# A change to a kernel

A Trainium2 kernel in raw Bass. Each change is traced through the code before it is run; then its result is given, and at the end why.

## The inputs

From the reference program:

~~~python
kernel_name = 'mk_adj_preln_d2_adj_r2_81eb5b'
_drawn_inputs = setup_inputs
def setup_inputs(seed: int=0):
    np.random.seed(seed)
    _w = jnp.asarray
    def _rec_inputs():
        import jax
        import jax.numpy as jnp
        _gk = jax.random.key(seed)
        x = -0.0005207 + 1.001 * jax.random.normal(jax.random.fold_in(_gk, 1), (8192, 128), jnp.float32)
        _w = (1.0 + jnp.arange(8192, dtype=jnp.float32)) ** (-0.5)
        _w = _w / _w.mean()
        _pij = jnp.clip(0.000488281 * _w[:, None] * _w[None, :], 0.0, 1.0)
        _a = jax.random.uniform(jax.random.fold_in(_gk, 2), (8192, 8192)) < _pij
        adj = _a.astype(jnp.int32)
        return (x, adj)
    x, adj = _rec_inputs()
    def _L0_gnn_setup():
        import jax, jax.numpy as jnp
        import numpy as np
        N = 4096
        D_IN = 128
        D_OUT = 128
        NEG_INF = -9000000000000000.0
        key = jax.random.key(seed)
        k1, k2, k3, k4 = jax.random.split(key, 4)
        node_features = jax.random.normal(k1, (N, D_IN), dtype=jnp.float32)
        adjacency_matrix = jax.random.randint(k2, (N, N), 0, 2, dtype=jnp.int32)
        W = jax.random.normal(k3, (D_OUT, D_IN), dtype=jnp.float32) / np.sqrt(D_IN)
        b_W = jnp.zeros((D_OUT,), dtype=jnp.float32)
        a_vec = jax.random.normal(k4, (2 * D_OUT,), dtype=jnp.float32) / np.sqrt(2 * D_OUT)
        b_a = jnp.zeros((1,), dtype=jnp.float32)
        return {'node_features': node_features, 'adjacency_matrix': adjacency_matrix, 'W': W, 'b_W': b_W, 'a_vec': a_vec, 'b_a': b_a}
    _L0_gnn_all = _L0_gnn_setup()
    _L0_gnn_in = {k: v for k, v in _L0_gnn_all.items() if k in ('W', 'b_W', 'a_vec', 'b_a')}
    del _L0_gnn_all
    def _L1_gnn_setup():
        import jax, jax.numpy as jnp
        import numpy as np
        N, F_IN, F_OUT = (4096, 128, 128)
        ALPHA = 0.2
        NEG = -9000000000000000.0
        key = jax.random.key(seed)
        k1, k2, k3, k4, k5 = jax.random.split(key, 5)
        h = jax.random.normal(k1, (N, F_IN), dtype=jnp.float32)
        adj = jax.random.randint(k2, (N, N), 0, 2, dtype=jnp.int32)
        W_w = jax.random.normal(k3, (F_IN, F_OUT), dtype=jnp.float32) / np.sqrt(F_IN)
        W_b = jax.random.normal(k4, (F_OUT,), dtype=jnp.float32) * 0.01
        a = jax.random.normal(k5, (2 * F_OUT, 1), dtype=jnp.float32) / np.sqrt(2 * F_OUT)
        return {'h': h, 'adj': adj, 'W_w': W_w, 'W_b': W_b, 'a': a}
    _L1_gnn_all = _L1_gnn_setup()
    _L1_gnn_in = {k: v for k, v in _L1_gnn_all.items() if k in ('W_w', 'W_b', 'a')}
    del _L1_gnn_all
    return {'x': x, 'adj': adj, 'L0_gnn_W': _L0_gnn_in['W'], 'L0_gnn_b_W': _L0_gnn_in['b_W'], 'L0_gnn_a_vec': _L0_gnn_in['a_vec'], 'L0_gnn_b_a': _L0_gnn_in['b_a'], 'L1_gnn_W_w': _L1_gnn_in['W_w'], 'L1_gnn_W_b': _L1_gnn_in['W_b'], 'L1_gnn_a': _L1_gnn_in['a']}
def setup_inputs(seed=0):
    import zlib
    import numpy as np
    out = dict(_drawn_inputs(seed))
    spreads = {'L0_gnn_b_W': (0.0, 0.1)}
    factors = {'L1_gnn_W_b': 6.954}
    for name, (base, spread) in spreads.items():
        noise = np.random.default_rng([zlib.crc32(name.encode()), seed]).standard_normal(out[name].shape)
        drawn = base * np.exp(spread * noise) if base else spread * noise
        out[name] = jnp.asarray(drawn.astype(out[name].dtype))
    for name, factor in factors.items():
        out[name] = (out[name] * factor).astype(out[name].dtype)
    return out
~~~

## The kernel

This version passes the check below. Parts that the changes do not touch are left out, as marked.

~~~python
import concourse.bass as bass
from concourse import mybir
from contextlib import ExitStack
import math
NODES = 8192
DIM = 128
LAYERS = 2
EPS = 1e-5
TILE = 128
TILES = NODES // TILE
QUADS = 4
QROWS = 32
SPAN = NODES // QUADS
RGROUPS = TILE // QROWS
BYTES = 4
BLOCKS = SPAN // (QROWS * BYTES)
CHUNKS = BLOCKS * BYTES
# ... lines 18 to 21 left out
ROW = 2 * PART
KAPPA = 4.0
LEAK = 0.2
NO_EDGE = 9e15
MAX_T, MAX_S, MAX_W, MAX_B, MIN_W = 4.0, 32.0, 1.0, 128.0, 2.0 ** -6
LIMITS = [MAX_W, MAX_B, MAX_S, MAX_T]
EDGE_WORD = 0x20202020
LOW_Z_WORD = [0x10101010, 0x02020202]
SHIFT_G1 = [0, 3]
SHIFT_G2 = [1, 4]
# ... lines 32 to 37 stand in the diff
class Tile:
    def __init__(self, k, u=None, step=2):
        self.k, self.u, self.step = k, u, step
        self.p, self.p4 = k % 2, k % 4
        self.t = k if u is None else step * u + k
        self.n = k // 2 if u is None else step // 2 * u + k // 2
        self.n4 = k // 4 if u is None else u + k // 4
    def plus(self, d):
        return Tile(self.k + d, self.u, self.step)
    @property
    def exists(self):
        return self.u is not None or 0 <= self.k < TILES
# ... lines 50 to 60 stand in the diff
        body(Tile(k))
def gat_kernel(nc, x, adj, w_0, b_w_0, a_vec_0, b_a_0, w_1, b_w_1, a_1, out):
    F32, F16, I8, I32, U32, FP8 = (mybir.dt.float32, mybir.dt.float16, mybir.dt.int8, mybir.dt.int32,
                                   mybir.dt.uint32, mybir.dt.float8e4)
    ALU, ACT, AX = mybir.AluOpType, mybir.ActivationFunctionType, mybir.AxisListType
    ds = bass.ds
    mask_dram = nc.dram_tensor("mask_bytes", (TILES // 2, 128, NODES), I8, kind="Internal").ap()
    rows_dram = [nc.dram_tensor(f"node_rows_{l}", (TILES, TILE, 2 * ROW), F16, kind="Internal").ap() for l in range(LAYERS)]
    st_dram = [nc.dram_tensor(f"neg_s_and_t_{l}", (2, NODES), F32, kind="Internal").ap() for l in range(LAYERS)]
    x1_dram = nc.dram_tensor("x_after_layer_0", (NODES, DIM), F32, kind="Internal").ap()
    with ExitStack() as ctx:
        def sb(name, shape, dt):
            return ctx.enter_context(nc.sbuf_tensor(name, shape, dt))
        def ps(name):
            return ctx.enter_context(nc.psum_tensor(name, [128, 512], F32))
        def sem(name):
            return ctx.enter_context(nc.semaphore(name))
        adj_sb = sb("adj_sb", [128, RGROUPS, SPAN], I32)
        sign_a = sb("sign_a", [128, 2, NODES], I8)
        sign_z = sb("sign_z", [128, 2, NODES], I8)
        pair_a = sb("pair_a", [128, NODES], I8)
# ... lines 82 to 92 stand in the diff
        h_sum = sb("h_sum", [128, DIM], F32)
        h_mean = sb("h_mean", [128, DIM], F32)
        part_a = sb("part_a", [128, 2, ROW], F32)
        part_ac = sb("part_ac", [128, 2, ROW], F32)
        joined = sb("joined", [128, 2, PART], F32)
        empty = sb("empty", [128, 2, 1], F32)
        den = sb("den", [128, 2, 1], F32)
        rden = sb("rden", [128, 2, 1], F32)
# ... lines 101 to 112 left out
        ident = sb("ident", [128, 128], F32)
# ... lines 114 to 121 left out
        id_and_a = [sb(f"id_and_a_{l}", [128, EXT], F32) for l in range(LAYERS)]
        w_ext = [sb(f"w_ext_{l}", [128, EXT], F32) for l in range(LAYERS)]
        bias = [sb(f"bias_{l}", [128, EXT], F32) for l in range(LAYERS)]
        n_limits = len(LIMITS)
        largest = sb("largest", [128, LAYERS * n_limits], F32)
        limit_row = sb("limit_row", [128, LAYERS * n_limits], F32)
        broken = sb("broken", [128, LAYERS * (n_limits + 1)], F32)
        verdict = sb("verdict", [128, 2], F32)
# ... lines 130 to 138 stand in the diff
        cast_done = sem("cast_done")
        packed, pair_stored, pair_loaded = sem("packed"), sem("pair_stored"), sem("pair_loaded")
        class LayerSems:
            def __init__(self, l):
                self.zsign_act, self.zsign_dve = sem(f"zsign_act_{l}"), sem(f"zsign_dve_{l}")
                self.edge_bits, self.turned = sem(f"edge_bits_{l}"), sem(f"turned_{l}")
                self.g1_ready, self.g_ready = sem(f"g1_ready_{l}"), sem(f"g_ready_{l}")
                self.tile_summed = sem(f"tile_summed_{l}")
                self.part_a, self.part_ac, self.fin = sem(f"part_a_{l}"), sem(f"part_ac_{l}"), sem(f"fin_{l}")
                self.x_old = [sem(f"x_old_{l}_{p}") for p in range(2)]
                self.x_stored = [sem(f"x_stored_{l}_{p}") for p in range(2)]
                self.stats, self.mean_var = sem(f"stats_{l}"), sem(f"mean_var_{l}")
                self.centred, self.var_eps, self.rstd = sem(f"centred_{l}"), sem(f"var_eps_{l}"), sem(f"rstd_{l}")
                self.turned_ps, self.centred_t = sem(f"turned_ps_{l}"), sem(f"centred_t_{l}")
                self.h_raw, self.ext = sem(f"h_raw_{l}"), sem(f"ext_{l}")
                self.h_sum, self.h_mean, self.st_kept = sem(f"h_sum_{l}"), sem(f"h_mean_{l}"), sem(f"st_kept_{l}")
# ... lines 155 to 162 stand in the diff
        broken_known, broken_counted, path_known = sem("broken_known"), sem("broken_counted"), sem("path_known")
        limits = sem("limits")
        x_src = [x, x1_dram]
        x_dst = [x1_dram, out]
        def row_slot(l, T):
            return (T.p4, T.n4) if l == 0 else (T.p, T.n)
        FIN = 6
        def x_of(l, T):
# ... lines 171 to 174 left out
        def _(sp):
            def load_adj(T, r):
                for a in range(QUADS):
                    sp.nop(nofuse=True)
                    sp.dma_start(adj_sb[QROWS * a:QROWS * (a + 1), r, :],
                                 adj[ds(T.t * TILE + QROWS * r, QROWS), SPAN * a:SPAN * (a + 1)]) \
                      .then_inc(adj_loaded[r], 16)
            def load_x_old(l, T):
                if T.u is not None or T.k >= 2:
                    sp.wait_ge(S[l].fin, FIN * (T.t - 1))
                sp.nop(nofuse=True)
                sp.dma_start(x_old[:, T.p, :], x_src[l][ds(T.t * TILE, TILE), :]).then_inc(S[l].x_old[T.p], 16)
            def store_x_new(l, T):
                sp.wait_ge(S[l].fin, FIN * (T.t + 1))
                sp.nop(nofuse=True)
                sp.dma_start(x_dst[l][ds(T.t * TILE, TILE), :], x_new[:, T.p, :]).then_inc(S[l].x_stored[T.p], 16)
            def store_rows(l, T):
                sp.wait_ge(S[l].low, T.t + 1)
                sp.nop(nofuse=True)
# ... lines 194 to 212 stand in the diff
                sp.dma_start(dst.rearrange("p (b k) r -> p b (k r)", k=BYTES),
                             src.rearrange("b (j k) r -> j b (k r)", k=BYTES)).then_inc(S[l].rows_loaded[g], 16)
# ... lines 215 to 221 stand in the diff
                sp.dma_start(a_raw[1][:], a_1.rearrange("(c p) o -> p (c o)", p=DIM)).then_inc(weights_loaded, 16)
                sp.dma_start(b_raw[0][:], b_w_0.rearrange("(p o) -> p o", o=1)).then_inc(weights_loaded, 16)
                sp.dma_start(b_raw[1][:], b_w_1.rearrange("(p o) -> p o", o=1)).then_inc(weights_loaded, 16)
                sp.dma_start(b_a_sb[:], b_a_0.partition_broadcast(128)).then_inc(weights_loaded, 16)
            for g in range(1, TILES // first):
                sp.dma_start(x_all[:, first * g:first * (g + 1), :], x_tiles[:, first * g:first * (g + 1), :]).then_inc(x_rest, 16)
            for r in range(RGROUPS):
                load_adj(Tile(0), r)
            def load_quadrant(a):
                for p in range(4):
                    sp.wait_ge(S[0].rows_stored[p], 16 * BLOCKS // 4 * (a + 1))
                for g in range(VGROUPS):
                    load_rows(0, a, g)
            for a in range(QUADS):
                for k in range(BLOCKS * a, BLOCKS * a + NODE_STEP):
                    store_rows(0, Tile(k))
                if a:
                    load_quadrant(a - 1)
# ... lines 240 to 246 stand in the diff
            def store_pair(T):
                sp.wait_ge(packed, T.t + 1)
                sp.nop(nofuse=True)
                sp.dma_start(mask_dram[ds(T.n, 1), :, :].rearrange("o p c -> p (o c)"), pair_a[:]).then_inc(pair_stored, 16)
            def load_pair(T):
                T.wait_before(sp, S[1].edge_bits, 1)
                sp.nop(nofuse=True)
                sp.dma_start(pair_a[:], mask_dram[ds(T.n, 1), :, :].rearrange("o p c -> p (o c)")).then_inc(pair_loaded, 16)
            def layer_0_tile(T):
                if T.plus(1).exists:
                    for r in range(RGROUPS):
                        sp.wait_ge(cast_done, RGROUPS * T.t + r + 1)
# ... lines 259 to 266 left out
            sweep(sp, layer_0_tile)
            load_x_old(0, Tile(TILES - 1))
            def reload_rows(g):
                for a in range(QUADS):
                    if (a, g) != (QUADS - 1, VGROUPS - 1):
# ... lines 272 to 280 left out
            store_pair(Tile(TILES - 1))
            sp.wait_ge(pair_stored, 16 * TILES // 2)
            load_pair(Tile(0))
            for g in range(1, VGROUPS - 1):
                sp.wait_ge(rows_free, g + 1)
                reload_rows(g)
            sp.wait_ge(S[0].tile_summed, TILES)
            reload_rows(VGROUPS - 1)
# ... lines 289 to 295 stand in the diff
            for p in range(2):
                sp.wait_ge(S[0].x_stored[p], 16 * TILES // 2)
            load_x_old(1, Tile(0))
            load_x_old(1, Tile(1))
            def layer_1_tile(T):
                if T.p == 1 and T.plus(1).exists:
                    load_pair(T.plus(1))
                if T.plus(-2).exists:
                    store_x_new(1, T.plus(-2))
                    load_x_old(1, T)
            for k in range(HEAD):
                layer_1_tile(Tile(k))
            with sp.Fori(HEAD // 2, TAIL // 2) as u:
# ... lines 309 to 313 left out
            store_x_new(1, Tile(TILES - 1))
            for p in range(2):
                sp.wait_ge(S[1].x_stored[p], 16 * TILES // 2)
        @block.gpsimd
        def _(pool):
            pool.memset(minus_half[:], -0.5).then_inc(ident_ready, 1)
            pool.memset(averager[:], 1.0 / NODES).then_inc(ident_ready, 1)
            pool.memset(ident[:], 0.0).then_inc(ident_ready, 1)
# ... lines 322 to 327 stand in the diff
                T.wait_before(pool, S[l].ext, 2)
                pool.nop(nofuse=True)
                pool.tensor_tensor(rstd[:, T.p, :], var_eps[:, T.p, :], minus_half[:], ALU.pow).then_inc(S[l].rstd, 1)
            def node_rest(l, T):
                pool.wait_ge(S[l].ext, T.t + 1)
                if T.u is None and T.k == 0:
                    if l:
                        pool.wait_ge(S[0].h_mean, 1)
# ... lines 336 to 346 left out
                if T.u is not None or used:
                    pool.wait_ge(S[l].rows_stored[slot], 16 * used)
                pool.nop(nofuse=True)
                pool.tensor_scalar(row_parts[:, slot, ROW:ROW + PART], ext[:, T.p, 0:PART], b_and_d[:, T.p, 1:2], 1.0,
                                   ALU.mult, ALU.mult).then_inc(S[l].high_d, 1)
            for l in range(LAYERS):
                if l:
                    pool.wait_ge(S[0].nat_ps, 1)
# ... lines 355 to 360 stand in the diff
                    if rest.exists:
                        node_rest(l, rest)
                sweep(pool, body, trail=1 - l, step=[NODE_STEP, 2][l])
        @block.tensor
        def _(pe):
            pe.wait_ge(weights_loaded, 7 * 16)
            pe.wait_ge(ident_ready, 4)
            for l in range(LAYERS):
                pe.transpose(ps_t[l][:, 0:128], w_raw[l][:], ident[:]).then_inc(setup_pe, 1)
            pe.wait_ge(setup_dve, LAYERS)
            w_oi = [w_raw[0], w_tr[1]]
            for l in range(LAYERS):
                pe.matmul(ps_h[:, 8 * l:8 * l + 5], w_oi[l][:], id_and_a[l][:, DIM:EXT], start=True, stop=True) \
                  .then_inc(setup_pe, 1)
                pe.matmul(acc[0][l][:, 0:EXT], b_wide[l][:], id_and_a[l][:], start=True, stop=True).then_inc(setup_pe, 1)
            pe.wait_ge(setup_dve, LAYERS + 1)
            def turn(l, T):
                pe.wait_ge(S[l].centred, T.t + 1)
                T.wait_before(pe, S[l].centred_t, 2)
                pe.transpose(ps_t[T.p][:, 0:DIM], centred[:, T.p, :], ident[:]).then_inc(S[l].turned_ps, 1)
            def project(l, T):
                pe.wait_ge(S[l].centred_t, T.t + 1)
                T.wait_before(pe, S[l].ext, 1)
                pe.matmul(ps_h[:, 0:EXT], centred_t[:, T.p, :], w_ext[l][:], start=True, stop=True).then_inc(S[l].h_raw, 1)
            def close_nodes(l):
# ... lines 386 to 391 stand in the diff
                if T.u is None and T.k == 0:
                    turn(0, T)
                    turn(0, T.plus(1))
                project(0, T)
                if T.plus(2).exists:
                    turn(0, T.plus(2))
            sweep(pe, first_nodes, step=NODE_STEP)
            close_nodes(0)
            turn_at, project_at = 8, 24
            for l in range(LAYERS):
                def tile(T):
                    pe.wait_ge(S[l].g_ready, T.t + 1)
                    T.wait_before(pe, S[l].part_a, 2)
                    T.wait_before(pe, S[l].part_ac, 2)
                    pe.nop(nofuse=True)
                    stationary = [m[:, T.p, :].bitcast(FP8).rearrange("p (b i k) -> p b k i", b=BLOCKS, k=BYTES)
                                  for m in (g1, g2)]
                    for c in range(CHUNKS):
                        if T.u is None and T.k == 0 and c % (CHUNKS // VGROUPS) == 0:
                            pe.wait_ge(S[l].rows_loaded[c // (CHUNKS // VGROUPS)], 16 * QUADS)
                        for s in range(2):
                            mm = pe.matmul(acc[T.p][s][:, 0:ROW], stationary[s][:, c // BYTES, c % BYTES, :],
                                           node_rows[:, c, ROW * s:ROW * (s + 1)],
                                           start=(c == 0), stop=(c == CHUNKS - 1), skip_group_check=True)
                        if l == 0 and T.u is None and T.k == TILES - 1 and c % (CHUNKS // VGROUPS) == CHUNKS // VGROUPS - 1 \
                                and c < CHUNKS - 1:
                            mm.then_inc(rows_free, 1)
                        if l == 0 and T.plus(-2).exists:
                            if c == turn_at:
                                turn(1, T.plus(-2))
                            if c == project_at:
                                project(1, T.plus(-2))
# ... lines 424 to 434 stand in the diff
                        turn(1, Tile(k))
                        project(1, Tile(k))
                    close_nodes(1)
        @block.scalar
        def _(act):
            def node_copy(l, T):
                act.wait_ge(S[l].turned_ps, T.t + 1)
                T.wait_before(act, S[l].h_raw, 2)
                nc.scalar.copy(centred_t[:, T.p, :], ps_t[T.p][:, 0:DIM]).then_inc(S[l].centred_t, 1)
            def node_high(l, T):
# ... lines 445 to 449 left out
                if T.u is not None or used:
# ... lines 451 to 458 left out
            def cast(T, r):
                if r == 0 and (T.u is not None or T.k >= 2):
                    act.wait_ge(S[0].edge_bits, T.t - 1)
                    act.wait_ge(packed, T.t - 1)
                act.wait_ge(adj_loaded[r], 16 * QUADS * (T.t + 1))
                nc.scalar.activation(sign_a[:, T.p, SPAN * r:SPAN * (r + 1)], adj_sb[:, r, :], ACT.Sign, scale=-1.0) \
                  .then_inc(cast_done, 1)
            def z_sign(l, T, r):
                if r == 0:
                    T.wait_before(act, S[l].turned, 2)
                nc.scalar.activation(sign_z[:, T.p, SPAN * r:SPAN * (r + 1)], t_row[:], ACT.Sign, scale=-1.0,
                                     bias=neg_s[:, ds(RGROUPS * T.t + r, 1)]).then_inc(S[l].zsign_act, 1)
            def part_one(l, T):
                act.wait_ge(S[l].tile_summed, T.t + 1)
# ... lines 473 to 478 stand in the diff
                    act.wait_ge(S[l - 1].part_ac, TILES)
                    act.wait_ge(S[l - 1].part_a, TILES)
                nc.scalar.activation(coef_a[:], nat[:, 0:TILES], ACT.Exp, scale=-1.0).then_inc(S[l].coefs, 1)
                nc.scalar.activation(coef_c[:], nat[:, 0:TILES], ACT.Exp, scale=-LEAK).then_inc(S[l].coefs, 1)
            def first_nodes(T):
                if T.u is None and T.k == 0:
                    node_copy(0, T)
                if T.plus(1).exists:
                    node_copy(0, T.plus(1))
                node_high(0, T)
                if T.u is None and T.k >= TILES - RGROUPS:
                    cast(Tile(0), T.k - (TILES - RGROUPS))
            sweep(act, first_nodes, step=NODE_STEP)
# ... lines 492 to 499 stand in the diff
            cast(Tile(1), 2)
            cast(Tile(1), 3)
            for r in range(2):
                z_sign(0, Tile(1), r)
            def layer_0_tile(T):
                before, done, ahead = T.plus(-2), T.plus(-1), T.plus(2)
                if done.exists:
# ... lines 507 to 511 left out
                if ahead.exists:
                    z_sign(0, ahead, 0)
                    cast(ahead, 1)
                    z_sign(0, ahead, 1)
                    cast(ahead, 2)
                if before.exists:
                    node_high(1, before)
                if ahead.exists:
# ... lines 520 to 527 stand in the diff
                for r in range(2):
                    z_sign(1, Tile(k), r)
            def layer_1_tile(T):
                if T.plus(-1).exists:
                    part_one(1, T.plus(-1))
                if T.plus(2).exists:
                    for r in range(2):
                        z_sign(1, T.plus(2), r)
            sweep(act, layer_1_tile, trail=1)
        @block.vector
        def _(dve):
# ... lines 539 to 564 left out
            dve.wait_ge(weights_loaded, 7 * 16)
            dve.wait_ge(ident_ready, 4)
            steps = sem("setup_steps")
# ... lines 568 to 573 left out
            for l in range(LAYERS):
                ia = id_and_a[l]
                step(nc.vector.tensor_copy(ia[:, 0:DIM], ident[:]))
# ... lines 577 to 581 left out
                step(nc.vector.tensor_scalar(b_wide[l][:], ident[:], 0.0, b_raw[l][:, 0:1], ALU.mult, ALU.add))
            settle()
            for l in range(LAYERS):
                dve.wait_ge(setup_pe, l + 1)
                nc.vector.tensor_copy(w_tr[l][:], ps_t[l][:, 0:128]).then_inc(setup_dve, 1)
# ... lines 587 to 590 left out
            for l in range(LAYERS):
                step(nc.vector.tensor_copy(w_ext[l][:, DIM:EXT], ps_h[:, 8 * l:8 * l + 5]))
                step(nc.vector.tensor_copy(bias[l][:], acc[0][l][:, 0:EXT]))
# ... lines 594 to 620 left out
            def z_sign(l, T, r):
                if T.u is None and T.k < 2 and l:
                    dve.wait_ge(S[l - 1].turned, TILES)
                T.wait_before(dve, S[l].turned, 2)
                nc.vector.tensor_scalar(sign_z[:, T.p, SPAN * r:SPAN * (r + 1)], t_row[:],
                                        neg_s[:, ds(RGROUPS * T.t + r, 1)], -1.0, ALU.is_gt, ALU.mult) \
                  .then_inc(S[l].zsign_dve, 1)
            def mask_bits(l, T):
                if l == 0:
                    dve.wait_ge(cast_done, RGROUPS * (T.t + 1))
# ... lines 631 to 634 left out
                dve.wait_ge(S[l].zsign_act, 2 * (T.t + 1))
                dve.wait_ge(S[l].zsign_dve, 2 * (T.t + 1))
                bits = sign_z[:, T.p, :].bitcast(U32)
                nc.vector.scalar_tensor_tensor(out=bits, in0=bits, scalar=LOW_Z_WORD[T.p], in1=edges,
                                               op0=ALU.bitwise_xor, op1=ALU.bitwise_and).then_inc(S[l].edge_bits, 1)
            def pack(T):
                edges, pair = sign_a[:, T.p, :].bitcast(U32), pair_a[:].bitcast(U32)
                if T.p == 0:
                    if T.u is not None or T.k:
# ... lines 644 to 649 left out
            def turn_bits(l, T):
                dve.wait_ge(S[l].edge_bits, T.t + 1)
                if T.u is None and T.k < 2 and l:
                    dve.wait_ge(S[l - 1].tile_summed, TILES)
                T.wait_before(dve, S[l].tile_summed, 2)
                nc.vector.transpose(g2[:, T.p, :].bitcast(U32).rearrange("p (b r i) -> p r b i", r=RGROUPS, i=QROWS),
                                    sign_z[:, T.p, :].bitcast(U32).rearrange("p (r b i) -> p r b i", r=RGROUPS, i=QROWS)) \
                  .then_inc(S[l].turned, 1)
            def split_g1(l, T):
                dve.wait_ge(S[l].turned, T.t + 1)
# ... lines 660 to 667 left out
            def finish_weigh(l, T):
                dve.wait_ge(S[l].part_a, T.t + 1)
                dve.wait_ge(S[l].tile_summed, T.t + 1)
                nc.vector.scalar_tensor_tensor(out=part_ac[:, T.p, :], in0=acc[T.p][1][:, 0:ROW], scalar=coef_c[:, ds(T.t, 1)],
                                               in1=part_a[:, T.p, :], op0=ALU.mult, op1=ALU.add).then_inc(S[l].part_ac, 1)
            def finish_join(l, T):
                dve.wait_ge(S[l].part_ac, T.t + 1)
                nc.vector.tensor_tensor(joined[:, T.p, :], part_ac[:, T.p, 0:PART], part_ac[:, T.p, PART:ROW], ALU.add) \
# ... lines 676 to 689 left out
            def finish_add(l, T):
                dve.wait_ge(S[l].fin, FIN * T.t + 5)
                dve.wait_ge(S[l].x_old[T.p], 16 * (T.n + 1))
                if T.u is not None or T.k >= 2:
# ... lines 694 to 703 left out
                ins.then_inc(limits, 1)
                dve.wait_ge(limits, n_limit_steps[0])
            def keep_largest(l, k, values):
                limit_step(nc.vector.tensor_reduce(largest[:, n_limits * l + k:n_limits * l + k + 1], values, AX.X, ALU.max,
                                                   apply_absolute_value=True))
            def measure_layer(l):
                keep_largest(l, 0, w_ext[l][:, 0:DIM])
# ... lines 711 to 717 stand in the diff
                    limit_step(nc.vector.tensor_scalar(broken[:, LAYERS * n_limits + l:LAYERS * n_limits + l + 1],
# ... lines 719 to 724 stand in the diff
                limit_step(nc.vector.tensor_reduce(verdict[:, 1:2], counts[:, LAYERS * n_limits:], AX.X, ALU.max))
                limit_step(nc.vector.tensor_scalar(verdict[:, 0:1], verdict[:, 0:1], 0.0, None, ALU.is_gt))
# ... lines 727 to 754 stand in the diff
                if behind.exists:
                    node_low(0, behind, 0)
                if ahead.exists:
                    node_mean(0, ahead)
                if behind.exists:
                    node_low(0, behind, 1)
# ... lines 761 to 767 stand in the diff
            for l in range(LAYERS):
                open_layer(l)
                def tile(T):
                    ahead, done, before = T.plus(1), T.plus(-1), T.plus(-2)
                    done_nodes, before_nodes = l == 0 and done.exists, l == 0 and before.exists
                    if ahead.exists:
                        z_sign(l, ahead, 2)
                    if done.exists:
# ... lines 776 to 788 left out
                    if ahead.exists:
                        if l == 0 and T.u is None and T.k < 1:
# ... lines 791 to 802 left out
                    if done_nodes:
                        node_stats(1, done)
                    if before_nodes:
                        node_low(1, before, 0)
                    if done_nodes:
                        node_mean(1, done)
                    if before_nodes:
                        node_low(1, before, 1)
# ... lines 811 to 816 stand in the diff
        h_all = wide[:, 0:NODES].rearrange("p (t d) -> p t d", d=DIM)
        score = wide[:, NODES:2 * NODES]
        t_wide = masks[:].rearrange("p m s c -> p (m s c)").bitcast(F32)
        adj_rows = adj_sb[:].rearrange("p r c -> p (r c)")
        limit = adj_rows.bitcast(F32)
        row_max, row_sum, row_scale = den[:, 0, :], empty[:, 0, :], rden[:, 0, :]
        scalar_of = nat[:, 0:TILES]
        class GeneralSems:
            def __init__(self, l):
                self.x_loaded, self.x_normal, self.scaled = sem(f"gx_loaded_{l}"), sem(f"gx_normal_{l}"), sem(f"gx_scaled_{l}")
                self.node_steps, self.turned, self.copied = sem(f"gnode_steps_{l}"), sem(f"gturned_{l}"), sem(f"gcopied_{l}")
                self.projected, self.node_done = sem(f"gprojected_{l}"), sem(f"gnode_done_{l}")
                self.nat_turned, self.nat_copied = sem(f"gnat_turned_{l}"), sem(f"gnat_copied_{l}")
                self.st_stored, self.t_loaded = sem(f"gst_stored_{l}"), sem(f"gt_loaded_{l}")
                self.rows_loaded, self.row_steps = sem(f"grows_loaded_{l}"), sem(f"grow_steps_{l}")
                self.shifted, self.exp_done = sem(f"gshifted_{l}"), sem(f"gexp_done_{l}")
                self.p_turned, self.p_copied, self.p_used = sem(f"gp_turned_{l}"), sem(f"gp_copied_{l}"), sem(f"gp_used_{l}")
                self.x_done, self.x_stored = sem(f"gx_done_{l}"), sem(f"gx_stored_{l}")
        G = [GeneralSems(l) for l in range(LAYERS)]
        general_block = ctx.enter_context(nc.Block())
        def in_order(eng, counter, base, steps):
            done = [0]
            def step(ins):
# ... lines 840 to 842 left out
                eng.wait_ge(counter, base + done[0])
                eng.nop(nofuse=True)
            return step
        @general_block.sync
        def _(sp):
            with sp.If(sp.value_load(use_general[0:1, 0:1]) > 0):
                for l in range(LAYERS):
                    g = G[l]
                    with sp.Fori(0, TILES) as t:
                        sp.dma_start(x_old[:, 0, :], x_src[l][ds(t * TILE, TILE), :]).then_inc(g.x_loaded, 16)
# ... lines 853 to 855 left out
                    sp.dma_start(st_dram[l].rearrange("c (t m) -> (c t) m", m=TILE), nat_t[:]).then_inc(g.st_stored, 16)
                    sp.wait_ge(g.st_stored, 16)
                    sp.dma_start(t_wide, st_dram[l][1, :].partition_broadcast(128)).then_inc(g.t_loaded, 16)
                    with sp.Fori(0, TILES) as t:
                        sp.dma_start(adj_rows, adj[ds(t * TILE, TILE), :]).then_inc(g.rows_loaded, 16)
                        sp.dma_start(x_old[:, 0, :], x_src[l][ds(t * TILE, TILE), :]).then_inc(g.rows_loaded, 16)
                        sp.wait_ge(g.x_done, t + 1)
                        sp.nop(nofuse=True)
                        sp.dma_start(x_dst[l][ds(t * TILE, TILE), :], x_new[:, 0, :]).then_inc(g.x_stored, 16)
# ... lines 865 to 867 left out
        def _(pool):
            with pool.If(pool.value_load(use_general[0:1, 0:1]) > 0):
                for l in range(LAYERS):
                    with pool.Fori(0, TILES) as t:
# ... lines 872 to 875 left out
        def _(pe):
            with pe.If(pe.value_load(use_general[0:1, 0:1]) > 0):
                for l in range(LAYERS):
                    g = G[l]
                    with pe.Fori(0, TILES) as t:
                        pe.wait_ge(g.x_normal, t + 1)
                        pe.nop(nofuse=True)
                        pe.transpose(ps_t[0][:, 0:DIM], centred[:, 0, :], ident[:]).then_inc(g.turned, 1)
# ... lines 884 to 889 left out
                    pe.transpose(ps_t[0][:, 0:128], nat[:], ident[:]).then_inc(g.nat_turned, 1)
                    pe.wait_ge(g.nat_copied, 1)
                    with pe.Fori(0, TILES) as t:
                        pe.wait_ge(g.exp_done, t + 1)
                        pe.nop(nofuse=True)
                        for c in range(TILES):
                            pe.transpose(ps_t[0][:, 0:TILE], score[:, c * TILE:(c + 1) * TILE], ident[:]).then_inc(g.p_turned, 1)
                            pe.wait_ge(g.p_copied, TILES * t + c + 1)
                            pe.nop(nofuse=True)
                            pe.matmul(acc[0][0][:, 0:DIM], centred_t[:, 0, :], h_all[:, c, :],
# ... lines 900 to 905 left out
        def _(act):
            with act.If(act.value_load(use_general[0:1, 0:1]) > 0):
                for l in range(LAYERS):
                    g = G[l]
                    with act.Fori(0, TILES) as t:
                        act.wait_ge(g.turned, t + 1)
                        act.nop(nofuse=True)
                        nc.scalar.copy(centred_t[:, 0, :], ps_t[0][:, 0:DIM]).then_inc(g.copied, 1)
                        act.wait_ge(g.node_done, t + 1)
                        act.nop(nofuse=True)
                    with act.Fori(0, TILES) as t:
# ... lines 917 to 919 left out
                        with act.Fori(0, TILES) as c:
                            act.wait_ge(g.p_turned, TILES * t + c + 1)
                            act.nop(nofuse=True)
                            nc.scalar.copy(centred_t[:, 0, :], ps_t[0][:, 0:TILE]).then_inc(g.p_copied, 1)
# ... lines 924 to 926 left out
        def _(dve):
            node_steps, row_steps = 5, 7
            with dve.If(dve.value_load(use_general[0:1, 0:1]) > 0):
                for l in range(LAYERS):
                    g = G[l]
                    with dve.Fori(0, TILES) as t:
# ... lines 933 to 945 left out
                        step(nc.vector.tensor_copy(nat[:].rearrange("p (c t) -> p c t", c=2)[:, :, ds(t, 1)],
# ... lines 947 to 952 left out
                    nc.vector.tensor_copy(nat_t[:], ps_t[0][:, 0:128]).then_inc(g.nat_copied, 1)
                    dve.wait_ge(g.t_loaded, 16)
                    with dve.Fori(0, TILES) as t:
# ... lines 956 to 972 left out
                        nc.vector.scalar_tensor_tensor(out=x_new[:, 0, :], in0=acc[0][0][:, 0:DIM], scalar=row_scale,
# ... lines 974 to 992 left out
~~~

## The check

Each version is built for the chip and then run in the instruction-level simulator with its race detector on. The run must end, and the outputs must be finite and agree with the reference within bounds. A version can fail by a data race, a semaphore race, a deadlock, NaN or inf, wrong values, a read of memory that it has not written, or a refusal by the build. The simulator fills memory that was never written with NaN and refuses most reads of bytes that still belong to an earlier tile.

## Change 1, to the kernel above

~~~diff
--- before.py
+++ after.py
@@ -32,6 +32,8 @@
 KEEP_WORD = [0x30303030, 0x06060606]
 VGROUPS = 4
 PER_GROUP = BLOCKS // VGROUPS
+X_GROUP = 16
+X_HEAD = 8
 HEAD = 4
 TAIL = 62
 NODE_STEP = 4
@@ -50,11 +52,11 @@
     def wait_before(self, eng, sem, back):
         if self.u is not None or self.k - back >= 0:
             eng.wait_ge(sem, self.t - back + 1)
-def sweep(eng, body, trail=0, step=2):
+def sweep(eng, body, trail=0, step=2, head=HEAD):
     end = TILES - step
-    for k in range(HEAD):
+    for k in range(head):
         body(Tile(k))
-    with eng.Fori(HEAD // step, end // step) as u:
+    with eng.Fori(head // step, end // step) as u:
         for k in range(step):
             body(Tile(k, u, step))
     for k in range(end, TILES + trail):
@@ -82,11 +84,13 @@
         masks = sb("masks", [128, 2, 2, NODES], I8)
         g1, g2 = masks[:, 0, :, :], masks[:, 1, :, :]
         x_all = masks[:].rearrange("p m s c -> p (m s c)").bitcast(F32).rearrange("p (t d) -> p t d", d=DIM)
+        picks = sign_z[:].rearrange("p s c -> p (s c)").bitcast(F32)
+        pick_s = picks[:, 0:RGROUPS * 128].rearrange("p (r q) -> p r q", q=128)
+        pick_t = picks[:, RGROUPS * 128:(RGROUPS + BLOCKS) * 128].rearrange("p (b q) -> p b q", q=128)
         t_row = sb("t_row", [128, SPAN], F32)
         node_rows = sb("node_rows", [128, CHUNKS, 2 * ROW], F16)
         nat = sb("nat", [128, 2 * TILES], F32)
         nat_t = sb("nat_t", [128, TILE], F32)
-        s_strip = sb("s_strip", [128, TILES * RGROUPS], F32)
         neg_s = sb("neg_s", [128, TILES * RGROUPS], F32)
         coef_a = sb("coef_a", [128, TILES], F32)
         coef_c = sb("coef_c", [128, TILES], F32)
@@ -130,9 +134,10 @@
         use_general = sb("use_general", [128, 1], I32)
         acc = [[ps(f"acc_{p}_{s}") for s in range(2)] for p in range(2)]
         ps_t = [ps(f"ps_t_{p}") for p in range(2)]
+        t_banks = acc[0] + acc[1]
         ps_h = ps("ps_h")
         ps_mean = ps("ps_mean")
-        weights_loaded, ident_ready = sem("weights_loaded"), sem("ident_ready")
+        weights_loaded, ident_ready, picks_ready = sem("weights_loaded"), sem("ident_ready"), sem("picks_ready")
         setup_pe, setup_dve = sem("setup_pe"), sem("setup_dve")
         x_head, x_rest, rows_free = sem("x_head"), sem("x_rest"), sem("rows_free")
         adj_loaded = [sem(f"adj_loaded_{r}") for r in range(RGROUPS)]
@@ -155,8 +160,9 @@
                 self.b_and_d, self.high_b, self.high_d, self.low = \
                     sem(f"b_and_d_{l}"), sem(f"high_b_{l}"), sem(f"high_d_{l}"), sem(f"low_{l}")
                 self.rows_stored = [sem(f"rows_stored_{l}_{p}") for p in range(4 - 2 * l)]
-                self.nat_ps, self.nat_sb, self.nat_stored = sem(f"nat_ps_{l}"), sem(f"nat_sb_{l}"), sem(f"nat_stored_{l}")
-                self.t_row, self.s_strip = sem(f"t_row_{l}"), sem(f"s_strip_{l}")
+                self.nat_ps, self.nat_sb = sem(f"nat_ps_{l}"), sem(f"nat_sb_{l}")
+                self.s_picked, self.t_picked = sem(f"s_picked_{l}"), sem(f"t_picked_{l}")
+                self.t_row_dve, self.t_row_act = sem(f"t_row_dve_{l}"), sem(f"t_row_act_{l}")
                 self.neg_s, self.mean_kept, self.coefs = sem(f"neg_s_{l}"), sem(f"mean_kept_{l}"), sem(f"coefs_{l}")
                 self.rows_loaded = [sem(f"rows_loaded_{l}_{g}") for g in range(VGROUPS)]
         S = [LayerSems(l) for l in range(LAYERS)]
@@ -194,19 +200,6 @@
                 slot, _ = row_slot(l, T)
                 sp.dma_start(rows_dram[l][ds(T.t, 1), :, :].rearrange("o p r -> p (o r)"), row_parts[:, slot, :]) \
                   .then_inc(S[l].rows_stored[slot], 16)
-            def spread_layer(l):
-                sp.wait_ge(S[l].nat_sb, 1)
-                sp.dma_start(st_dram[l].rearrange("c (t m) -> (c t) m", m=TILE), nat_t[:]).then_inc(S[l].nat_stored, 16)
-                sp.wait_ge(S[l].nat_stored, 16)
-                if l:
-                    sp.wait_ge(S[l - 1].zsign_dve, 2 * TILES)
-                    sp.wait_ge(S[l - 1].zsign_act, 2 * TILES)
-                for a in range(QUADS):
-                    quad = slice(QROWS * a, QROWS * (a + 1))
-                    sp.dma_start(s_strip[quad, :].rearrange("p (g i) -> p g i", i=QROWS),
-                                 st_dram[l][0, :].rearrange("(g p i) -> p g i", p=QROWS, i=QROWS)).then_inc(S[l].s_strip, 16)
-                    sp.dma_start(t_row[quad, :],
-                                 st_dram[l][1, SPAN * a:SPAN * (a + 1)].partition_broadcast(QROWS)).then_inc(S[l].t_row, 16)
             def load_rows(l, a, g):
                 src = rows_dram[l][BLOCKS * a + PER_GROUP * g:BLOCKS * a + PER_GROUP * (g + 1), :, :]
                 dst = node_rows[QROWS * a:QROWS * (a + 1), BYTES * PER_GROUP * g:BYTES * PER_GROUP * (g + 1), :]
@@ -215,7 +208,7 @@
             sp.dma_start(w_raw[0][:], w_0).then_inc(weights_loaded, 16)
             sp.dma_start(w_raw[1][:], w_1).then_inc(weights_loaded, 16)
             x_tiles = x.rearrange("(t m) d -> m t d", m=TILE)
-            first = 8
+            first = X_GROUP
             sp.dma_start(x_all[:, 0:first, :], x_tiles[:, 0:first, :]).then_inc(x_head, 16)
             with nc.allow_non_contiguous_dma(reason="weight vectors onto partitions, once"):
                 sp.dma_start(a_raw[0][:], a_vec_0.rearrange("(c p) -> p c", p=DIM)).then_inc(weights_loaded, 16)
@@ -240,7 +233,6 @@
                 with sp.Fori(BLOCKS // NODE_STEP * a + 1, BLOCKS // NODE_STEP * (a + 1)) as u:
                     for k in range(NODE_STEP):
                         store_rows(0, Tile(k, u, NODE_STEP))
-            spread_layer(0)
             load_quadrant(QUADS - 1)
             load_x_old(0, Tile(0))
             load_x_old(0, Tile(1))
@@ -289,7 +281,6 @@
             store_x_new(0, Tile(TILES - 1))
             store_rows(1, Tile(TILES - 2))
             store_rows(1, Tile(TILES - 1))
-            spread_layer(1)
             for p in range(2):
                 sp.wait_ge(S[1].rows_stored[p], 16 * TILES // 2)
             load_rows(1, QUADS - 1, VGROUPS - 1)
@@ -322,6 +313,17 @@
             pool.wait_ge(ident_ready, 3)
             pool.affine_select(out=ident[:], in_=ident[:], compare_op=ALU.not_equal, fill=1.0, base=0,
                                pattern=[[-1, 128]], channel_multiplier=1).then_inc(ident_ready, 1)
+            pool.wait_ge(ident_ready, 4)
+            t_columns = ident[:, TILES:2 * TILES].rearrange("p (a b) -> p b a", a=QUADS)
+            def build_picks():
+                for r in range(RGROUPS):
+                    pool.tensor_copy(pick_s[:, r, :].rearrange("p (a i) -> p a i", a=QUADS),
+                                     ident[:, QROWS * r:QROWS * (r + 1)].unsqueeze(1).to_broadcast([128, QUADS, QROWS])) \
+                        .then_inc(picks_ready, 1)
+                for b in range(BLOCKS):
+                    pool.tensor_copy(pick_t[:, b, :].rearrange("p (a i) -> p a i", a=QUADS),
+                                     t_columns[:, b, :].unsqueeze(2).to_broadcast([128, QUADS, QROWS])).then_inc(picks_ready, 1)
+            build_picks()
             nat_v = nat[:].rearrange("p (c t) -> p c t", c=2)
             def node_step(l, T):
                 pool.wait_ge(S[l].var_eps, T.t + 1)
@@ -355,6 +357,9 @@
                     pool.wait_ge(S[0].coefs, 2)
                     pool.wait_ge(limits, n_limits)
                 def body(T):
+                    if l and T.u is None and T.k == TILES - 2:
+                        pool.wait_ge(S[0].turned, TILES)
+                        build_picks()
                     if T.exists:
                         node_step(l, T)
                     rest = T.plus(l - 1)
@@ -386,6 +391,17 @@
                 pe.wait_ge(S[l].st_kept, TILES)
                 pe.wait_ge(S[l].centred_t, TILES)
                 pe.transpose(ps_t[0][:, 0:128], nat[:], ident[:]).then_inc(S[l].nat_ps, 1)
+                pe.wait_ge(picks_ready, (l + 1) * (RGROUPS + BLOCKS))
+                for r in range(RGROUPS):
+                    pe.matmul(ps_t[1][:, TILES * r:TILES * (r + 1)], pick_s[:, r, :], nat[:, 0:TILES], start=True, stop=True) \
+                      .then_inc(S[l].s_picked, 1)
+                if l:
+                    pe.wait_ge(S[l - 1].part_a, TILES)
+                    pe.wait_ge(S[l - 1].part_ac, TILES)
+                pe.wait_ge(S[l].nat_sb, 1)
+                for b in range(BLOCKS):
+                    pe.matmul(t_banks[b // 4][:, 128 * (b % 4):128 * (b % 4 + 1)], pick_t[:, b, :], nat_t[:],
+                              start=True, stop=True).then_inc(S[l].t_picked, 1)
                 pe.wait_ge(S[l].h_sum, TILES)
                 pe.matmul(ps_mean[:, 0:DIM], averager[:], h_sum[:], start=True, stop=True).then_inc(S[l].h_mean, 1)
             def first_nodes(T):
@@ -424,11 +440,15 @@
                     mm.then_inc(S[l].tile_summed, 1)
                 if l == 1:
                     pe.wait_ge(broken_known, 1)
+                    pe.wait_ge(S[1].mean_kept, 1)
                     pe.matmul(ps_mean[:, DIM:DIM + LAYERS * (n_limits + 1)], averager[:], broken[:], start=True, stop=True) \
                       .then_inc(broken_counted, 1)
                 if l == 0:
                     pe.wait_ge(S[0].mean_kept, 1)
                     pe.wait_ge(S[0].nat_sb, 1)
+                    pe.wait_ge(S[0].neg_s, 1)
+                pe.wait_ge(S[l].t_row_dve, 2)
+                pe.wait_ge(S[l].t_row_act, 2)
                 sweep(pe, tile)
                 if l == 0:
                     for k in range(TILES - 2, TILES):
@@ -473,6 +493,15 @@
                 T.wait_before(act, S[l].part_ac, 2)
                 nc.scalar.activation(part_a[:, T.p, :], acc[T.p][0][:, 0:ROW], ACT.Copy, scale=coef_a[:, ds(T.t, 1)]) \
                   .then_inc(S[l].part_a, 1)
+            def keep_t(l):
+                if l:
+                    act.wait_ge(S[l - 1].zsign_act, 2 * TILES)
+                    act.wait_ge(S[l - 1].zsign_dve, 2 * TILES)
+                for j in range(2, 4):
+                    act.wait_ge(S[l].t_picked, 4 * (j + 1))
+                    nc.scalar.copy(t_row[:, 512 * j:512 * (j + 1)], t_banks[j][:]).then_inc(S[l].t_row_act, 1)
+                act.wait_ge(S[l].t_row_act, 2)
+                act.wait_ge(S[l].t_row_dve, 2)
             def open_layer(l):
                 act.wait_ge(S[l].st_kept, TILES)
                 if l:
@@ -492,8 +521,8 @@
             open_layer(0)
             cast(Tile(1), 0)
             cast(Tile(1), 1)
+            keep_t(0)
             act.wait_ge(S[0].neg_s, 1)
-            act.wait_ge(S[0].t_row, 16 * QUADS)
             act.wait_ge(S[0].coefs, 2)
             for r in range(2):
                 z_sign(0, Tile(0), r)
@@ -520,8 +549,8 @@
                     cast(ahead, 3)
             sweep(act, layer_0_tile, trail=2)
             open_layer(1)
+            keep_t(1)
             act.wait_ge(S[1].neg_s, 1)
-            act.wait_ge(S[1].t_row, 16 * QUADS)
             act.wait_ge(S[1].coefs, 2)
             act.wait_ge(S[0].turned, TILES)
             for k in range(2):
@@ -711,7 +740,7 @@
                 keep_largest(l, 1, bias[l][:, 0:DIM])
                 keep_largest(l, 2, nat[:, 0:TILES])
                 keep_largest(l, 3, nat[:, TILES:2 * TILES])
-            def choose_path():
+            def mark_broken():
                 for l in range(LAYERS):
                     for k in range(n_limits):
                         limit_step(nc.vector.memset(limit_row[:, n_limits * l + k:n_limits * l + k + 1], LIMITS[k]))
@@ -719,6 +748,7 @@
                                                        largest[:, n_limits * l:n_limits * l + 1], MIN_W, None, ALU.is_lt))
                 nc.vector.tensor_tensor(broken[:, 0:LAYERS * n_limits], largest[:], limit_row[:], ALU.is_gt) \
                     .then_inc(broken_known, 1)
+            def choose_path():
                 dve.wait_ge(broken_counted, 1)
                 counts = ps_mean[:, DIM:DIM + LAYERS * (n_limits + 1)]
                 limit_step(nc.vector.tensor_reduce(verdict[:, 0:1], counts[:, 0:LAYERS * n_limits], AX.X, ALU.max))
@@ -727,28 +757,32 @@
                 limit_step(nc.vector.tensor_scalar(verdict[:, 1:2], verdict[:, 1:2], 128.0 / NODES, None, ALU.is_ge))
                 nc.vector.tensor_tensor(use_general[:], verdict[:, 0:1], verdict[:, 1:2], ALU.max).then_inc(path_known, 1)
             def open_layer(l):
+                dve.wait_ge(S[l].nat_ps, 1)
+                if l:
+                    dve.wait_ge(S[l - 1].t_picked, BLOCKS)
+                    dve.wait_ge(S[l - 1].zsign_act, 2 * TILES)
+                    dve.wait_ge(S[l - 1].zsign_dve, 2 * TILES)
+                nc.vector.tensor_copy(nat_t[:], ps_t[0][:, 0:128]).then_inc(S[l].nat_sb, 1)
+                dve.wait_ge(S[l].s_picked, RGROUPS)
+                nc.vector.tensor_copy(neg_s[:].rearrange("p (t r) -> p r t", r=RGROUPS),
+                                      ps_t[1][:, 0:RGROUPS * TILES].rearrange("p (r t) -> p r t", r=RGROUPS)) \
+                    .then_inc(S[l].neg_s, 1)
+                measure_layer(l)
+                if l == LAYERS - 1:
+                    mark_broken()
+                for j in range(2):
+                    dve.wait_ge(S[l].t_picked, 4 * (j + 1))
+                    nc.vector.tensor_copy(t_row[:, 512 * j:512 * (j + 1)], t_banks[j][:]).then_inc(S[l].t_row_dve, 1)
                 dve.wait_ge(S[l].h_mean, 1)
                 nc.vector.tensor_copy(h_mean[:], ps_mean[:, 0:DIM]).then_inc(S[l].mean_kept, 1)
-                dve.wait_ge(S[l].nat_ps, 1)
-                if l:
-                    dve.wait_ge(S[l - 1].nat_stored, 16)
-                nc.vector.tensor_copy(nat_t[:], ps_t[0][:, 0:128]).then_inc(S[l].nat_sb, 1)
-                measure_layer(l)
-                if l == LAYERS - 1:
-                    dve.wait_ge(S[l].mean_kept, 1)
-                    choose_path()
-                dve.wait_ge(S[l].s_strip, 16 * QUADS)
-                if l:
-                    dve.wait_ge(S[l - 1].zsign_act, 2 * TILES)
-                    dve.wait_ge(S[l - 1].zsign_dve, 2 * TILES)
-                nc.vector.transpose(neg_s[:], s_strip[:]).then_inc(S[l].neg_s, 1)
                 dve.wait_ge(S[l].neg_s, 1)
-                dve.wait_ge(S[l].t_row, 16 * QUADS)
+                dve.wait_ge(S[l].t_row_dve, 2)
+                dve.wait_ge(S[l].t_row_act, 2)
                 dve.wait_ge(S[l].mean_kept, 1)
                 dve.wait_ge(S[l].coefs, 2)
             def first_nodes(T):
-                if T.u is None and T.k == HEAD - 1:
-                    dve.wait_ge(x_rest, 16 * (TILES // 8 - 1))
+                if T.u is None and T.k == X_HEAD - 1:
+                    dve.wait_ge(x_rest, 16 * (TILES // X_GROUP - 1))
                 ahead, behind = T.plus(2), T.plus(-2)
                 if ahead.exists:
                     node_stats(0, ahead)
@@ -761,7 +795,7 @@
                 if ahead.exists:
                     node_centre(0, ahead)
                 node_ext(0, T)
-            sweep(dve, first_nodes, step=NODE_STEP)
+            sweep(dve, first_nodes, step=NODE_STEP, head=X_HEAD)
             for k in range(TILES - 2, TILES):
                 for s in range(2):
                     node_low(0, Tile(k), s)
@@ -811,6 +845,8 @@
                     if done_nodes:
                         node_centre(1, done)
                 tile(Tile(-1))
+                if l == LAYERS - 1:
+                    choose_path()
                 sweep(dve, tile, trail=2 - l)
         fast_path.close()
         wide = node_rows[:].rearrange("p c r -> p (c r)").bitcast(F32)
~~~

### Trace

**Step 1. The hunks in order.**
- Constants: `X_GROUP = 16`, `X_HEAD = 8`.
- `sweep` gains `head`.
- `picks`, `pick_s`, `pick_t` are fp32 views of `sign_z`; `s_strip` goes.
- `t_banks` names the four `acc` banks; `picks_ready` is new.
- Layer semaphores: `nat_stored`, `t_row`, `s_strip` go; `s_picked`, `t_picked`, `t_row_dve`, `t_row_act` come.
- sp: `spread_layer` and both calls go; the first x load grows to 16 tiles.
- pool: `build_picks` runs at the start and again in layer 1 at tile 62.
- pe: `close_nodes` gains 4 s matmuls into `ps_t[1]` and 16 t matmuls into `t_banks`; new waits precede the tile sweep.
- act: `keep_t` copies banks 2 and 3 to `t_row`.
- dve: `choose_path` is split into `mark_broken` and a later `choose_path`; `open_layer` is rewritten; `first_nodes` sweeps with head 8.

**Step 2. Sweep and x loads.** With step 4 and head 8 the unrolled tiles are 0..7, the loop runs u = 2..14 (tiles 8..59), and the tail is 60..63. Every tile comes once. sp loads tiles 0..15 on `x_head` and g = 1..3 on `x_rest`, 48 in all; dve waits `16 * (TILES // X_GROUP - 1)` = 48 at k = 7. Before that the furthest `ahead` is tile 6 + 2 = 8, inside the head group. Waits go by `T.t`, so other engines starting their loop at u = 1 do not disagree.

**Step 3. Do the picks carry the right values?** `sign_z` holds 16384 bytes per partition, 4096 fp32; the picks take 20 × 128 = 2560. `pick_s[m, r, 32a+i]` is ident[m, 32r+i], so the product with `nat[:, 0:64]` gives row 32a+i, column t = nat[32r+i, t], node 128t + 32r + i. The copy puts it at column 4t + r of `neg_s`. The old route: strip column 32g+i on row p held node 1024g + 32p + i; the 32×32 transpose put that at row i, column 32g+p, which is node 32·col + i. With col = 4t + r the two agree.

For t: `pick_t[m, b, 32a+i]` is 1 at m = 64 + 16a + b. Row 32a+i of the product is nat_t row 64 + 16a + b, nodes 2048a + 128b + n. It lands in bank b//4, column 128(b%4), and goes to `t_row` column 128b + n. That equals the removed load of `SPAN * a`. For a middle block, b = 6: bank 1, columns 256..383, `t_row` 768..895.

**Step 4. Pool operands.** The copies read `ident` in SBUF and write SBUF, with zero-step broadcasts on the source's free dims only; [128, 4, 32] on both sides. `pool.wait_ge(ident_ready, 4)` orders them after the select that finishes `ident`. No PSUM is touched, and each partition reads only itself.

**Step 5. `sign_z` sharing, layer 0.** Could z signs overwrite picks that pe is still reading? act's first `z_sign` follows `keep_t(0)`, which waits for `t_picked` 16 and both `t_row` counts; pe's s matmuls precede its t matmuls, and `neg_s` is awaited too. dve's first `z_sign` is in `tile(Tile(-1))`, after waits on `t_row_act` 2, itself behind `t_picked` 16. Ordered.

**Step 6. `sign_z` sharing, layer 1.** The second `build_picks` waits `S[0].turned` 64, and `turn_bits` is the last printed reader of a layer-0 sign slot; the `turned` of tile 63 stands behind its `mask_bits`, which waits for `zsign_act` and `zsign_dve`. Layer-1 writers come after `keep_t(1)` on act and after `open_layer(1)` on dve. `picks_ready` is then 40, and pe waits (1+1) × 20 = 40.

Does pool waiting at tile 62 stall what it waits for? `turn_bits(0, 63)` belongs to dve tile 62 as `ahead`, needing `tile_summed` 62, that is tile 61. pe tile 61 turns and projects layer-1 tile 59; dve there works on layer-1 nodes 61 and 60. Pool has served nodes up to 61 before the block. No cycle. The block is traced with `T.u is None`, since the tail starts at 62.

**Step 7. `nat` overwritten early?** pe now reads `nat` after `nat_ps`, while pool's layer-1 entry waits only for `S[0].nat_ps`, coefs and `limits`. The question is whether the s matmuls are covered. dve waits `s_picked` 4 before `measure_layer(0)`, whose four `limit_step`s produce the `limits` of 4 that pool awaits. So `pool.wait_ge(limits, n_limits)` carries the order.

**Step 8. `nat_t`, `neg_s`, `t_row` overwritten in layer 1.** dve waits `S[0].t_picked` 16 before rewriting `nat_t`, and both z-sign counts at 128 before `neg_s` and its half of `t_row`. act waits the same two counts before its half. Columns 0..1023 belong to dve and 1024..2047 to act, so the writes are disjoint.

**Step 9. PSUM.** `ps_t[1]`: pe waits `centred_t` 64, so act has read the last turn. Four start matmuls to one bank clear written-bits but not data, as the Trainium skill's PSUM page states, and none accumulates, so the 256 columns stay valid. dve reads at `s_picked` 4. The next writer is the layer-1 turn inside layer 0's sweep; pe waits `neg_s` and `nat_sb` first.

`t_banks`: in layer 1 pe waits `part_a` and `part_ac` 64, so both readers are done. Bank j is read at `t_picked` 4(j+1), when pe is on bank j+1 or later. The same PSUM page makes simultaneous access to one bank an error; here bank 0 is read from count 4, when matmul 4 writes bank 1. The tile sweep starts only after `t_row_dve` 2 and `t_row_act` 2.

`ps_mean`: the broken count waits `S[1].mean_kept`, so dve's read of the mean is over.

**Step 10. Deadlock over the new chain.** pe: `nat_ps`, s, wait `nat_sb`, t, h_mean. dve: wait `nat_ps`, copy, `s_picked`, measure, `t_picked` 4 and 8, h_mean, then `t_row_act`. act: coefs, casts, `t_picked` 12 and 16, then `t_row_dve`. Each wait is met by an earlier instruction elsewhere. act's casts of tile 1 need sp loads, which need tile 0's casts, already issued. In layer 1 pe needs `broken_known` and `mean_kept`, both inside `open_layer(1)`; `choose_path` waits after `tile(Tile(-1))`, whose printed waits name only layer-0 sums, z signs and the pair. pe's `part_ac` wait of 64 is already implied by `st_kept` 64.

**Step 11. What went with `spread_layer`.** sp lost its waits on `nat_sb` and z-sign counts. Next come `load_quadrant(3)`, with its own `rows_stored` waits, and first loads of `x_old`; at the end, `rows_stored` waits stand before `load_rows(1, ...)`, after `tile_summed` 64. `st_dram` is still written by the general path before being read there. SBUF shrinks by 1 KiB; semaphores grow by three.

**Step 12. Weighing.** Values, order, banks and counts close on printed lines. The riskiest new access is the s matmuls' read of `nat` after `nat_ps`, closed by `pool.wait_ge(limits, n_limits)` behind dve's `s_picked` wait; next is rebuilding picks in `sign_z`, closed by `pool.wait_ge(S[0].turned, TILES)`. Some neighbouring lines are left out and are not guessed at. The forecast is a pass.

Verdict before the run: it passes the check (chance of passing: 86 in 100).

### Result

The version passed the check.

## Why change 1 passed

A near version failed with a data race:

~~~text
PsumBankConflict: PSUM bank conflict (core 0): DVE READ(ps_mean) and the earlier PE WRITE(ps_mean) both use PSUM bank 7, partitions 0-31, and nothing orders them: the earlier instruction is PE instruction #8499 and engine DVE is only synchronized with PE instructions through #8498.
Prior Instruction I-2650 :  PE Matmult wait:S[broken_known]>=1 out=[dt.float32@ps_mean_set+128:[[512, 128], [1, 10]]] in=[dt.float32@broken_set:[[10, 128], [1, 10]], dt.float32@averager_set:[[128, 128], [1, 128]]] start_tensor_calc=True stop_tensor_calc=True tile_size=(128, 128) tile_position=(0, 0)  update:S[broken_counted]++1
[cut]
~~~

From that version to this one:

~~~diff
--- before.py
+++ after.py
@@ -441,4 +441,5 @@
                 if l == 1:
                     pe.wait_ge(broken_known, 1)
+                    pe.wait_ge(S[1].mean_kept, 1)
                     pe.matmul(ps_mean[:, DIM:DIM + LAYERS * (n_limits + 1)], averager[:], broken[:], start=True, stop=True) \
                       .then_inc(broken_counted, 1)
~~~

The fragile place is `ps_mean`. dve copies its columns 0..127 into `h_mean`, and pe writes the limit counts at column 128 onward in the same bank.

In the passing kernel `open_layer` waited for `S[l].mean_kept` before calling `choose_path()`, which then held the `broken` write. `broken_known` therefore implied that the mean had been read. The change moves that write into `mark_broken()`, ahead of the copy, so `broken_known` promises nothing about it. `pe.wait_ge(S[1].mean_kept, 1)` restores the order: that semaphore is incremented by the copy itself.

The near version differs only in lacking this wait. Its message names DVE's READ of `ps_mean` against PE instruction #8499, matmul I-2650, which waits on `broken_known` only and writes ten columns at +128. DVE is synchronized through #8498 only. The message does not quote the DVE instruction; likely it is the `h_mean` copy.

The deciding rule is in the Trainium skill's PSUM page: two engines on one bank and 32-partition quadrant collide even at disjoint columns. The message agrees. The page says the chip reports an error and a colliding read can return wrong data; a chip run of the near version is not run. The simulator's pass settles nothing about the chip.

The trace in hindsight. The forecast was right. Step 9 decided it: "the broken count waits `S[1].mean_kept`, so dve's read of the mean is over", the exact pair the near run reports. The trace did not record that moving `mark_broken` ahead of the copy made this wait necessary, and step 12 ranked other accesses as riskier.

Step 10 is false in saying the printed waits of `tile(Tile(-1))` "name only layer-0 sums, z signs and the pair". `z_sign(l, ahead, 2)` with tile 0 also waits `S[l - 1].turned` for 64.

Step 10's pair wait, and its claim that `st_kept` 64 implies `part_ac` 64, rest on left-out lines. For the simulator, the pass settles the doubts about deadlock and pick reuse.

To carry over. When a signal is moved ahead of a PSUM read that it used to follow, check every wait on that signal for the order it used to imply, and compare accesses by bank and quadrant, not by column.
